# Scalar-engine ordering in the first mixer pass, and the carry scan reworked per batch with the sum on the vector engine

A Trainium2 kernel in raw Bass, reviewed for correctness before it was run.

## The reference

~~~python
import numpy as np
import jax
import jax.numpy as jnp
def _softmax(x, axis=-1):
    return jax.nn.softmax(x, axis=axis)
def _gelu(x):
    return jax.nn.gelu(x, approximate=True)
def _silu(x):
    return jax.nn.silu(x)
def _sigmoid(x):
    return jax.nn.sigmoid(x)
def _layernorm(x, axis=-1, eps=1e-05):
    m = jnp.mean(x, axis=axis, keepdims=True)
    v = jnp.var(x, axis=axis, keepdims=True)
    return (x - m) / jnp.sqrt(v + eps)
def _scatter_add(tgt, idx, src, axis=0):
    return tgt.at[idx].add(src)
def _segment_sum(src, seg, n):
    return jax.ops.segment_sum(src, seg, n)
kernel_name = 'mk_seq_preln_d1_jaxref_r4_2e23f5'
def setup_inputs(seed: int=0):
    np.random.seed(seed)
    _w = jnp.asarray
    def _L0_attn_setup():
        import jax, jax.numpy as jnp
        import numpy as np
        B, T, D_MODEL, D_STATE = (8, 512, 256, 64)
        key = jax.random.key(seed)
        ks = jax.random.split(key, 10)
        def lecun(k, shape):
            fan_in = shape[0]
            return jax.random.normal(k, shape, dtype=jnp.float32) / jnp.sqrt(jnp.float32(fan_in))
        return {'x': jax.random.normal(ks[0], (B, T, D_MODEL), dtype=jnp.float32), 'W_in': lecun(ks[1], (D_MODEL, D_STATE)), 'b_in': jnp.zeros((D_STATE,), dtype=jnp.float32), 'W_gate': lecun(ks[2], (D_MODEL, D_MODEL)), 'b_gate': jnp.zeros((D_MODEL,), dtype=jnp.float32), 'W_out': lecun(ks[3], (D_MODEL, D_MODEL)), 'b_out': jnp.zeros((D_MODEL,), dtype=jnp.float32), 'A': lecun(ks[4], (D_STATE, D_STATE)) * 0.1, 'Bm': lecun(ks[5], (D_STATE, D_STATE)), 'C': lecun(ks[6], (D_MODEL, D_STATE)), 'D': lecun(ks[7], (D_MODEL, D_STATE))}
    _L0_attn_in = _L0_attn_setup()
    def _L0_ffn_setup():
        import jax, jax.numpy as jnp
        import numpy as np
        B, T, D, E = (4, 256, 256, 8)
        HD = 4 * D
        key = jax.random.key(seed)
        k1, k2, k3, k4 = jax.random.split(key, 4)
        std = 0.5 * D ** (-0.5)
        bound = 3.0 ** 0.5 * std
        x = jax.random.normal(k1, (B, T, D), dtype=jnp.float32)
        router_w = jax.random.normal(k2, (E, D), dtype=jnp.float32) * 0.02
        expert_fc = jax.random.uniform(k3, (E, D, HD), dtype=jnp.float32, minval=-bound, maxval=bound)
        expert_proj = jax.random.normal(k4, (E, D, HD), dtype=jnp.float32) * 0.02
        return {'x': x, 'router_w': router_w, 'expert_fc': expert_fc, 'expert_proj': expert_proj}
    _L0_ffn_in = _L0_ffn_setup()
    _d = {'L0_attn_x': _L0_attn_in['x'], 'L0_attn_W_in': _L0_attn_in['W_in'], 'L0_attn_b_in': _L0_attn_in['b_in'], 'L0_attn_W_gate': _L0_attn_in['W_gate'], 'L0_attn_b_gate': _L0_attn_in['b_gate'], 'L0_attn_W_out': _L0_attn_in['W_out'], 'L0_attn_b_out': _L0_attn_in['b_out'], 'L0_attn_A': _L0_attn_in['A'], 'L0_attn_Bm': _L0_attn_in['Bm'], 'L0_attn_C': _L0_attn_in['C'], 'L0_attn_D': _L0_attn_in['D'], 'L0_ffn_router_w': _L0_ffn_in['router_w'], 'L0_ffn_expert_fc': _L0_ffn_in['expert_fc'], 'L0_ffn_expert_proj': _L0_ffn_in['expert_proj']}
    _x0 = _d['L0_attn_x']
    _d['L0_attn_x'] = jax.random.normal(jax.random.fold_in(jax.random.key(seed), 1), (2, 2048, 256), dtype=_x0.dtype)
    del _x0
    return _d
def reference(L0_attn_x, L0_attn_W_in, L0_attn_b_in, L0_attn_W_gate, L0_attn_b_gate, L0_attn_W_out, L0_attn_b_out, L0_attn_A, L0_attn_Bm, L0_attn_C, L0_attn_D, L0_ffn_router_w, L0_ffn_expert_fc, L0_ffn_expert_proj):
    def _L0_attn_ref(x, W_in, b_in, W_gate, b_gate, W_out, b_out, A, Bm, C, D):
        import jax, jax.numpy as jnp
        import numpy as np
        B, T, D_MODEL, D_STATE = (8, 512, 256, 64)
        u = x @ W_in + b_in
        gate = jax.nn.sigmoid(x @ W_gate + b_gate)
        u_t_first = jnp.swapaxes(u, 0, 1)
        h0 = jnp.zeros((x.shape[0], A.shape[0]), dtype=x.dtype)
        def step(h, u_t):
            h = h @ A + u_t @ Bm
            return (h, h)
        _, hs = jax.lax.scan(step, h0, u_t_first)
        hs = jnp.swapaxes(hs, 0, 1)
        y = jnp.einsum('btn,dn->btd', hs, C) + jnp.einsum('btn,dn->btd', u, D)
        y = y * gate
        return y @ W_out + b_out
    def _L0_ffn_ref(x, router_w, expert_fc, expert_proj):
        import jax, jax.numpy as jnp
        import numpy as np
        B, T, D, E = (4, 256, 256, 8)
        HD = 4 * D
        logits = jnp.einsum('btd,ed->bte', x, router_w)
        probs = jax.nn.softmax(logits, axis=-1)
        expert_ids = jnp.argmax(probs, axis=-1)
        mask = jax.nn.one_hot(expert_ids, E, dtype=x.dtype)
        h = jnp.einsum('btd,edh->ebth', x, expert_fc)
        h = jnp.square(jax.nn.relu(h))
        out_e = jnp.einsum('ebth,edh->ebtd', h, expert_proj)
        output = jnp.einsum('ebtd,bte->btd', out_e, mask)
        return output
    x = L0_attn_x
    x = x + _L0_attn_ref(_layernorm(x, axis=-1), L0_attn_W_in, L0_attn_b_in, L0_attn_W_gate, L0_attn_b_gate, L0_attn_W_out, L0_attn_b_out, L0_attn_A, L0_attn_Bm, L0_attn_C, L0_attn_D)
    x = x + _L0_ffn_ref(_layernorm(x, axis=-1), L0_ffn_router_w, L0_ffn_expert_fc, L0_ffn_expert_proj)
    return x
_drawn_inputs = setup_inputs
def setup_inputs(seed=0):
    import zlib
    import numpy as np
    out = dict(_drawn_inputs(seed))
    spreads = {'L0_attn_b_in': (0.0, 0.1), 'L0_attn_b_gate': (0.0, 0.324), 'L0_attn_b_out': (0.0, 0.1)}
    factors = {}
    for name, (base, spread) in spreads.items():
        noise = np.random.default_rng([zlib.crc32(name.encode()), seed]).standard_normal(out[name].shape)
        drawn = base * np.exp(spread * noise) if base else spread * noise
        out[name] = jnp.asarray(drawn.astype(out[name].dtype))
    for name, factor in factors.items():
        out[name] = (out[name] * factor).astype(out[name].dtype)
    return out
~~~

## The kernel before

This version passed the check below.

Parts that the change does not touch are left out, as marked.

~~~python
from contextlib import ExitStack
import concourse.bass as bass
from concourse import mybir
ALU = mybir.AluOpType
ACT = mybir.ActivationFunctionType
F32 = mybir.dt.float32
F32R = mybir.dt.float32r
I32 = mybir.dt.int32
U32 = mybir.dt.uint32
AX_X = mybir.AxisListType.X
P = 128
def ssm_moe_kernel(nc, x, w_in, b_in, w_gate, b_gate, w_out, b_out, a_mat, ab_t, b_mat, c_t, d_t,
                   router_t, fc, proj, out):
    NB, T, D = x.shape
    S = a_mat.shape[0]
    NE = router_t.shape[1]
    HD = fc.shape[3]
    KC = D // P
    HC = HD // P
    NJ = P
    L = T // NJ
    NR = NB * L
    NTOK = NB * T
    BC = NB * NJ
    ROW = D + 2
    TT = 2 * P
    NT = NTOK // TT + NE - 1
    NSLOT = 2 * (NT + 2)
    WC = KC * HD + HC * D
    EPS = 1e-5
    assert NB == 2 and KC == 2 and S == 64 and L == 16 and HC == 8 and NE == 8 and BC == TT
    x_rows = x.rearrange("b (j i) d -> j b i d", i=L)
    scratch = nc.dram_tensor("x1_rows", (NTOK + 1, ROW), F32, kind="Internal").ap()
    scratch_rows = scratch[0:NTOK, :].rearrange("(b j i) w -> j b i w", b=NB, i=L)
    with ExitStack() as ctx:
        def sem(name):
            return ctx.enter_context(nc.semaphore(name))
        def allocator(stack):
            def sb(name, shape, dt=F32):
                return stack.enter_context(nc.sbuf_tensor(name, shape, dt))
# ... lines 41 to 46 left out
        wl0 = sb("wl0", [P, WC], F32R)
        ident = sb("ident", [P, P])
        ones = sb("ones", [P, P])
        tri = sb("tri", [P, P])
# ... lines 51 to 85 left out
        sb = allocator(mixer)
        hu = sb("hu", [P, L, BC])
        xn = sb("xn", [P, 2, NB, D])
        xt_h = sb("xt_h", [P, 2, KC, BC], F32R)
        xt_l = sb("xt_l", [P, 2, KC, BC], F32R)
        x2t = sb("x2t", [P, 2, KC, BC])
        u_rows = sb("u_rows", [S, 2, BC])
        yg = sb("yg", [P, 2, KC, BC])
        w_in_s = sb("w_in_s", [P, KC, 2 * S])
        w_in_h = sb("w_in_h", [P, KC, 2 * S], F32R)
# ... lines 96 to 110 left out
        pow_t = sb("pow_t", [S, 4, S])
        carry_w = sb("carry_w", [S, 10, S])
        carry_t = sb("carry_t", [S, 5, S])
        chunk_w = sb("chunk_w", [S, L, S])
# ... lines 115 to 121 left out
        rstd = sb("rstd", [P, L, NB])
        sums_t = sb("sums_t", [P, NB, S])
        carry = sb("carry", [S, 2, NB, NJ])
        stats2 = sb("stats2", [P, 2, NB, 6])
        mv2 = sb("mv2", [P, 2, NB, 2])
# ... lines 127 to 136 left out
        bank = [ctx.enter_context(nc.psum_tensor(f"bank{n}", [P, 512], F32)) for n in range(6)]
        bank67 = ctx.enter_context(nc.psum_tensor("bank67", [P, 2, 512], F32))
# ... lines 139 to 160 left out
        s_ecp = sem("s_ecp")
        s_cmm = sem("s_cmm")
        s_ccp = sem("s_ccp")
        s_bias = sem("s_bias")
        s_h = sem("s_h")
# ... lines 166 to 207 left out
        QI = L // 4
        R_COUNT = 15
        NWL = 16 * 13
        HALF = WC // 2
# ... lines 212 to 216 left out
        def _(sp):
# ... lines 218 to 226 left out
            sp.dma_start(w_gate_s[:], w_gate.rearrange("(k p) s -> p k s", p=P)).then_inc(s_wl, 16)
            with nc.allow_non_contiguous_dma(reason="bias vectors"):
                for n in range(2):
                    sp.dma_start(b_in_s[n * S:(n + 1) * S, :],
# ... lines 231 to 241 left out
            for q in range(4):
                sp.wait_ge(s_nm, (q + 1) * QI)
                sp.wait_ge(s_rc, (q + 1) * QI)
                sp.dma_start(scratch_rows[:, :, q * QI:(q + 1) * QI, :],
                             rows[:, :, q * QI:(q + 1) * QI, :]).then_inc(s_st, 16)
            with sp.Fori(0, NE - 1) as e:
                sp.wait_ge(s_wsp, e + 1)
                sp.wait_ge(s_wsd, e + 1)
# ... lines 250 to 254 left out
        def _(pool):
# ... lines 256 to 258 left out
            pool.dma_start(scratch[NTOK:NTOK + 1, :], zero_row[:]).then_inc(s_out, 32)
            pool.affine_select(out=ident[:], in_=ones[:], compare_op=ALU.is_equal, fill=0.0, base=0,
                               pattern=[[-1, P]], channel_multiplier=1).then_inc(s_const, 1)
            pool.wait_ge(s_const, 3)
            pool.tensor_copy(powers[:, L, :], ident[0:S, 0:S]).then_inc(s_const, 1)
            pool.memset(eps_s[:], EPS).then_inc(s_const, 1)
            pool.affine_select(out=tri[:], in_=ones[:], compare_op=ALU.is_gt, fill=0.0, base=0,
                               pattern=[[1, P]], channel_multiplier=-1).then_inc(s_const, 1)
            pool.iota(prefer[:], pattern=[[-1, NE]], base=NE, channel_multiplier=0,
                      allow_small_or_imprecise_dtypes=True).then_inc(s_const, 1)
            pool.iota(lane[:], pattern=[[1, P]], base=0, channel_multiplier=0,
                      allow_small_or_imprecise_dtypes=True).then_inc(s_const, 1)
            pool.iota(token[:], pattern=[[1, L], [T, NB]], base=-NTOK, channel_multiplier=L,
                      allow_small_or_imprecise_dtypes=True).then_inc(s_const, 1)
            pool.wait_ge(s_wl, NWL)
            pool.tensor_scalar(w_in_h[:], w_in_s[:], 1.0, 0.0, ALU.mult, ALU.add).then_inc(s_split, 1)
            pool.tensor_scalar(w_gate_h[:], w_gate_s[:], 1.0, 0.0, ALU.mult, ALU.add).then_inc(s_split, 1)
            pool.wait_ge(s_split, 2)
            pool.tensor_tensor(w_in_l[:], w_in_s[:], w_in_h[:].bitcast(F32), ALU.subtract).then_inc(s_split, 1)
            pool.tensor_tensor(w_gate_l[:], w_gate_s[:], w_gate_h[:].bitcast(F32), ALU.subtract).then_inc(s_split, 1)
            def split_weights(par, nth):
                wait_apart(pool, (s_raw, (nth + 1) * 32))
                for n in range(2):
                    c = slice(n * HALF, (n + 1) * HALF)
                    pool.tensor_scalar(wh[par][:, c], wraw[:, c], 1.0, 0.0, ALU.mult, ALU.add).then_inc(s_wsh, 1)
                pool.wait_ge(s_wsh, (nth + 1) * 2)
                c = slice(HALF, WC)
                pool.tensor_tensor(wl[par][:, c], wraw[:, c], wh[par][:, c].bitcast(F32),
                                   ALU.subtract).then_inc(s_wsp, 1)
            with pool.Fori(0, L) as i:
                pool.wait_ge(s_xn, i + 1)
                for b in range(NB):
                    row = rows[:, b, bass.ds(i, 1), 0:D].rearrange("p o d -> p (o d)")
                    last = pool.tensor_tensor(row, row, b_out_s[:], ALU.add)
                last.then_inc(s_bias, 1)
            split_weights(0, 0)
# ... lines 295 to 304 left out
            def store(t):
                pool.tensor_copy(id_out[:], ids[:, bass.ds(t * 2, 2)]).then_inc(s_odc, 1)
                wait_apart(pool, (s_odc, t + 1), (s_res, t + 2))
                for h in range(2):
                    pool.indirect_dma_start(out[:, :], bass.IndirectOffsetOnAxis(ap=id_out[:, h:h + 1], axis=0),
                                            result[:, h, :], None, bounds_check=NTOK - 1, oob_is_err=False) \
                        .then_inc(s_out, 16)
            fetch(0)
# ... lines 313 to 318 left out
            def run_tiles(first, end):
                with pool.Fori(first, end) as t:
                    pool.wait_ge(s_xe, t + 2)
                    fetch(t + 2)
                    pool.wait_ge(s_out, t * 32 + 32)
                    store(t)
            with pool.Fori(0, NE // 2 - 1) as q:
                for par in range(2):
                    e = q * 2 + par
                    first, end = expert_tiles(e)
                    pool.wait_ge(s_pj, first + 1)
                    split_weights(1 - par, e + 1)
                    run_tiles(first, end)
            first, end = expert_tiles(NE - 2)
            pool.wait_ge(s_pj, first + 1)
            split_weights(1, NE - 1)
            run_tiles(first, end)
            first, end = expert_tiles(NE - 1)
            run_tiles(first, end)
            pool.wait_ge(s_out, end * 32 + 32)
        @block.scalar
        def _(act):
            def copies(n, pairs):
                act.wait_ge(s_pmm, n)
                for dst, src in pairs:
                    last = act.copy(dst, src)
                last.then_inc(s_pcp, 1)
            for n, m in enumerate((1, 2, 4, 8)):
                new = bank[5][0:S, 0:m * S]
                pairs = [(powers[:, L - 2 * m:L - m, :].rearrange("p k s -> p (k s)"), new),
                         (pow_t[:, n, :], bank[2][0:S, 0:S])]
                if m == 8:
                    pairs.append((carry_w[:, 0, :], bank[5][0:S, 0:S]))
                copies(n + 1, pairs)
            copies(5, [(chunk_w[:, 0:8, :].rearrange("p k s -> p (k s)"), bank[0][0:S, :]),
                       (chunk_w[:, 8:16, :].rearrange("p k s -> p (k s)"), bank[1][0:S, :])])
            for r in range(3):
                copies(6 + 2 * r, [(carry_w[:, 3 * r + 1, :], bank[5][0:S, 0:S]),
                                   (carry_t[:, 2 * r, :], bank[2][0:S, 0:S])])
                pairs = [(carry_w[:, 3 * r + 2:3 * r + 4, :].rearrange("p k s -> p (k s)"), bank[5][0:S, 0:2 * S])]
                if r < 2:
                    pairs.append((carry_t[:, 2 * r + 1, :], bank[2][0:S, 0:S]))
                copies(7 + 2 * r, pairs)
            act.wait_ge(s_const, 5)
            act.wait_ge(s_stat, 6)
            act.activation(std[:], var[:], ACT.Sqrt, bias=eps_s[:, 0:1]).then_inc(s_std, 1)
            act.wait_ge(s_wl, NWL)
            def block_a(i, par, free):
                act.wait_ge(s_xt, i + 1)
                if free:
                    act.wait_ge(s_g, i - 1)
                act.copy(xt_h[:, par, :, :].rearrange("p k c -> p (k c)"), bank[par][:, :]).then_inc(s_xth, 1)
                act.wait_ge(s_u, i + 1)
                if free:
                    act.wait_ge(s_e, i - 1)
                act.activation(u_rows[:, par, :], bank[2][0:S, 0:BC], ACT.Identity, bias=b_in_s[0:S, 0:1])
                act.activation(hu[S:2 * S, bass.ds(i, 1), :].rearrange("p o c -> p (o c)"), bank[2][S:2 * S, 0:BC],
                               ACT.Identity, bias=b_in_s[S:2 * S, 0:1]).then_inc(s_us, 1)
                act.wait_ge(s_g, i + 1)
                for m in range(KC):
                    last = act.activation(gate[:, m, bass.ds(i, 1), :].rearrange("p o c -> p (o c)"),
                                          bank[3 + par][:, m * BC:(m + 1) * BC], ACT.Sigmoid,
                                          bias=b_gate_s[:, m:m + 1])
                last.then_inc(s_gs, 1)
            block_a(0, 0, False)
            block_a(1, 1, False)
            with act.Fori(1, L // 2) as q:
                for par in range(2):
                    block_a(q * 2 + par, par, True)
            def block_b(i, par, upto=4 * L):
                if upto == 4 * L or upto < L - 1:
                    act.wait_ge(s_h, i + 1)
                    act.copy(hu[0:S, bass.ds(i + 1, 1), 0:NJ].rearrange("p o c -> p (o c)"),
                             bank[2][0:S, 0:NJ]).then_inc(s_hs0, 1)
                if upto == 4 * L or 1 <= upto < L + 1:
                    act.wait_ge(s_mv, i)
                    if upto >= 3:
                        act.wait_ge(s_rc, i - 2)
                    act.activation(std2[:, 1 - par, :], mv2[:, 1 - par, :, 1], ACT.Sqrt,
                                   bias=eps_s[:, 0:1]).then_inc(s_std2, 1)
                if upto == 4 * L or 3 <= upto < L + 3:
                    act.wait_ge(s_xt2, i - 2)
                    if upto >= 5:
                        act.wait_ge(s_lg, i - 4)
                    act.copy(x2t[:, 1 - par, :, :].rearrange("p k c -> p (k c)"),
                             bank[1 - par][:, :]).then_inc(s_x2s, 1)
            for i in range(6):
                block_b(i, i % 2, i)
            with act.Fori(3, L // 2 - 1) as q:
                for par in range(2):
                    block_b(q * 2 + par, par)
            for i in range(L - 2, L + 3):
                block_b(i, i % 2, i)
            act.wait_ge(s_rt, 2)
            act.activation(prob[:], prob[:], ACT.Exp).then_inc(s_exp, 1)
            def high_x(t):
                act.wait_ge(s_xet, t + 1)
                act.copy(xe_h[:].rearrange("p k c -> p (k c)"), bank[4][:, :]).then_inc(s_xeh, 1)
            act.wait_ge(s_ids, 1)
            high_x(0)
            with act.Fori(0, NE) as e:
                first = act.value_load(bounds[0:1, bass.ds(e, 1)], min_val=0, max_val=NT - 1)
                end = act.value_load(bounds[0:1, bass.ds(e + 1, 1)], min_val=1, max_val=NT)
                with act.Fori(first, end) as t:
                    def square(c):
                        act.wait_ge(s_relu, t * HC + (c + 1))
                        act.activation(hid_h[:, c, :], relu_s[:, c % 4, :], ACT.Square).then_inc(s_sqh, 1)
                    for c in range(HC):
                        act.wait_ge(s_fc, t * HC + (c + 1))
                        if c >= 4:
                            act.wait_ge(s_sqs, t * HC + (c - 3))
                        else:
                            act.wait_ge(s_xel, t + 1)
                        act.activation(relu_s[:, c % 4, :], bank[c % 4][:, 0:TT], ACT.Relu).then_inc(s_relu, 1)
# ... lines 433 to 437 left out
        def _(pe):
            def three_pass(dst, lhs, rhs, start, stop):
                pe.matmul(dst, lhs[1], rhs[0], start=start, stop=False)
                pe.matmul(dst, lhs[0], rhs[1], start=False, stop=False)
                return pe.matmul(dst, lhs[0], rhs[0], start=False, stop=stop)
            def one(dst, lhs, rhs):
                return pe.matmul(dst, lhs, rhs, start=True, stop=True)
            pe.wait_ge(s_ab, 32)
            at, bt = ab_t_s[:, 0:S], ab_t_s[:, S:2 * S]
# ... lines 447 to 457 left out
            for r in range(3):
                b1, b2 = carry_w[:, 3 * r, :], carry_w[:, 3 * r + 1, :]
                t2 = carry_t[:, 2 * r, :]
                if r:
# ... lines 462 to 464 left out
                pe.wait_ge(s_pcp, 6 + 2 * r)
                last = one(bank[5][0:S, 0:2 * S], t2, carry_w[:, 3 * r:3 * r + 2, :].rearrange("p k s -> p (k s)"))
                if r < 2:
                    last = one(bank[2][0:S, 0:S], b2, t2)
# ... lines 469 to 471 left out
            one(bank[3][:, 0:D], ab_t_s[:], c_t_s[:]).then_inc(s_yc, 1)
            def turn(src, par, done):
                for k in range(KC):
                    for b in range(NB):
                        last = pe.transpose(bank[par][:, k * BC + b * NJ:k * BC + (b + 1) * NJ],
                                            src[:, par, b, k * P:(k + 1) * P], ident[:])
                last.then_inc(done, 1)
            def turn_a(i, par, free):
                pe.wait_ge(s_xn, i + 1)
                if free:
                    pe.wait_ge(s_xtl, i - 1)
                turn(xn, par, s_xt)
            def block_a(i, par, nth):
                pe.wait_ge(s_xtl, i + 1)
                xs = lambda k: (xt_h[:, par, k, :], xt_l[:, par, k, :])
                if nth:
                    pe.wait_ge(s_us, i)
                for k in range(KC):
                    last = three_pass(bank[2][:, 0:BC], (w_in_h[:, k, :], w_in_l[:, k, :]), xs(k), k == 0, k == KC - 1)
                last.then_inc(s_u, 1)
                if nth >= 2:
                    pe.wait_ge(s_gs, i - 1)
                for m in range(KC):
                    for k in range(KC):
                        w = (w_gate_h[:, k, m * P:(m + 1) * P], w_gate_l[:, k, m * P:(m + 1) * P])
                        last = three_pass(bank[3 + par][:, m * BC:(m + 1) * BC], w, xs(k), k == 0, k == KC - 1)
                last.then_inc(s_g, 1)
                pe.wait_ge(s_us, i + 1)
                for b in range(NB):
                    last = pe.matmul(bank67[:, b, 0:S], u_rows[:, par, b * NJ:(b + 1) * NJ],
                                     chunk_w[:, bass.ds(i, 1), :].rearrange("p o s -> p (o s)"),
                                     start=(nth == 0), stop=(nth == L - 1))
                last.then_inc(s_e, 1)
            pe.wait_ge(s_split, 4)
            pe.wait_ge(s_pcp, 11)
            turn_a(0, 0, False)
            turn_a(1, 1, False)
            pe.wait_ge(s_ycs, 2)
            block_a(0, 0, 0)
            turn_a(2, 0, True)
            block_a(1, 1, 1)
            with pe.Fori(1, L // 2 - 1) as q:
                for par in range(2):
                    i = q * 2 + par
                    turn_a(i + 1, 1 - par, True)
                    block_a(i, par, 2)
            turn_a(L - 1, 1, True)
            block_a(L - 2, 0, L - 2)
            block_a(L - 1, 1, L - 1)
            pe.wait_ge(s_ecp, 1)
            for b in range(NB):
                last = pe.transpose(bank[0][0:S, b * NJ:(b + 1) * NJ], sums_t[:, b, :], ident[:])
            last.then_inc(s_cmm, 1)
            for r in range(4):
                pe.wait_ge(s_ccp, r + 1)
                dst = bank[1 - r % 2][0:S, 0:BC]
                pe.matmul(dst, ident[0:S, 0:S], carry[:, r % 2, :, :].rearrange("p b j -> p (b j)"),
                          start=True, stop=False)
                dst = dst.rearrange("p (b j) -> p b j", b=NB)
                terms = range(1, 4 if r < 3 else 2)
                for k in terms:
                    far = k * 4 ** r
                    last = pe.matmul(dst[:, :, far:], carry_w[:, 3 * r + k - 1, :],
                                     carry[:, r % 2, :, 0:NJ - far], start=False, stop=(k == terms[-1]))
                last.then_inc(s_cmm, 1)
            def block_b(i, par, upto=4 * L):
                live = lambda lo, hi: upto == 4 * L or lo <= upto < hi
                if live(0, L - 1):
                    if upto == 0:
                        pe.wait_ge(s_ccp, 5)
                    else:
                        pe.wait_ge(s_hs0, i)
                        pe.wait_ge(s_hs1, i)
                    for b, dst in enumerate((bank[2][0:S, 0:NJ], bank67[0:S, 1, 0:NJ])):
                        last = one(dst, step_w[:], hu[:, bass.ds(i, 1), b * NJ:(b + 1) * NJ]
                                   .rearrange("p o c -> p (o c)"))
                    last.then_inc(s_h, 1)
                if live(0, L):
                    if upto == L - 1:
                        pe.wait_ge(s_hs0, i)
                        pe.wait_ge(s_hs1, i)
                    if upto >= 2:
                        pe.wait_ge(s_yg, i - 1)
                    for m in range(KC):
                        last = one(bank[3 + par][:, m * BC:(m + 1) * BC], ycat[:, m * P:(m + 1) * P],
                                   hu[:, bass.ds(i, 1), :].rearrange("p o c -> p (o c)"))
                    last.then_inc(s_y, 1)
                if live(1, L + 1):
                    pe.wait_ge(s_yg, i)
                    if upto >= 2:
                        pe.wait_ge(s_x1, i - 1)
                    for b in range(NB):
                        for m in range(KC):
                            last = pe.matmul(bank[5][:, b * D:(b + 1) * D], yg[:, 1 - par, m, b * NJ:(b + 1) * NJ],
                                             w_out_s[:, m, :], start=(m == 0), stop=(m == KC - 1))
                    last.then_inc(s_o, 1)
                if live(3, L + 3):
                    pe.wait_ge(s_xn2, i - 2)
                    if upto >= 5:
                        pe.wait_ge(s_x2s, i - 4)
                    turn(xn, 1 - par, s_xt2)
                if live(4, L + 4):
                    pe.wait_ge(s_x2s, i - 3)
                    for b in range(NB):
                        for k in range(KC):
                            last = pe.matmul(bank67[:, 0, bass.ds(i * (NB * NE) + (b * NE - 4 * NB * NE), NE)],
                                             x2t[:, par, k, b * NJ:(b + 1) * NJ], router_s[:, k, :],
                                             start=(k == 0), stop=(k == KC - 1))
                    last.then_inc(s_lg, 1)
            pe.wait_ge(s_ycs, 2)
            for i in range(6):
                block_b(i, i % 2, i)
            with pe.Fori(3, L // 2 - 1) as q:
                for par in range(2):
                    block_b(q * 2 + par, par)
# ... lines 587 to 598 left out
            def turn_x(t):
                pe.wait_ge(s_xe, t + 1)
                for k in range(KC):
                    for h in range(2):
                        last = pe.transpose(bank[4][:, k * TT + h * P:k * TT + (h + 1) * P],
                                            xe[:, h, k * P:(k + 1) * P], ident[:])
                last.then_inc(s_xet, 1)
            pe.wait_ge(s_ids, 1)
            pe.sem_inc(s_pj, 1)
            turn_x(0)
            with pe.Fori(0, NE // 2) as q:
                for par in range(2):
                    e = q * 2 + par
                    first = pe.value_load(bounds[0:1, bass.ds(e, 1)], min_val=0, max_val=NT - 1)
                    end = pe.value_load(bounds[0:1, bass.ds(e + 1, 1)], min_val=1, max_val=NT)
                    wait_apart(pe, (s_wsp, e + 1), (s_wsd, e + 1))
                    with pe.Fori(first, end) as t:
                        def hidden(c):
                            if c >= 4:
# ... lines 618 to 643 left out
        def _(dve):
            for q in range(4):
                dve.wait_ge(s_x[q], 16 * NB)
                with dve.Fori(q * QI, (q + 1) * QI) as i:
                    for b in range(NB):
                        last = dve.bn_stats(stats[:, bass.ds(i, 1), b, :].rearrange("p o s -> p (o s)"),
                                            rows[:, b, bass.ds(i, 1), 0:D].rearrange("p o d -> p (o d)"))
                    last.then_inc(s_bn0, 1)
            dve.wait_ge(s_bn0, L)
            dve.tensor_tensor(mean_sum[:], stats[:, :, :, 1], stats[:, :, :, 4], ALU.add).then_inc(s_stat, 1)
            dve.tensor_tensor(mean_dif[:], stats[:, :, :, 1], stats[:, :, :, 4], ALU.subtract).then_inc(s_stat, 1)
            dve.tensor_tensor(var_sum[:], stats[:, :, :, 2], stats[:, :, :, 5], ALU.add).then_inc(s_stat, 1)
            dve.wait_ge(s_stat, 3)
            dve.tensor_scalar(neg_mean[:], mean_sum[:], -0.5, None, ALU.mult).then_inc(s_stat, 1)
# ... lines 658 to 660 left out
            dve.scalar_tensor_tensor(out=var[:], in0=var_sum[:], scalar=1.0 / D, in1=mean_dif[:],
                                     op0=ALU.mult, op1=ALU.add).then_inc(s_stat, 1)
            dve.wait_ge(s_std, 1)
            dve.reciprocal(rstd[:], std[:]).then_inc(s_stat, 1)
            dve.wait_ge(s_yc, 1)
            dve.tensor_copy(ycat[0:S, :], bank[3][0:S, 0:D]).then_inc(s_ycs, 1)
            dve.tensor_tensor(ycat[S:2 * S, :], bank[3][S:2 * S, 0:D], d_t_s[S:2 * S, :], ALU.add).then_inc(s_ycs, 1)
            dve.wait_ge(s_stat, 7)
            def norm1(i, par, free):
                if free:
                    dve.wait_ge(s_xt, i - 1)
                for b in range(NB):
                    last = dve.tensor_scalar(xn[:, par, b, :],
                                             rows[:, b, bass.ds(i, 1), 0:D].rearrange("p o d -> p (o d)"),
                                             neg_mean[:, bass.ds(i, 1), b], rstd[:, bass.ds(i, 1), b],
                                             ALU.add, ALU.mult)
                last.then_inc(s_xn, 1)
            def low1(i, par):
                dve.wait_ge(s_xth, i + 1)
                dve.tensor_tensor(xt_l[:, par, :, :].rearrange("p k c -> p (k c)"), bank[par][:, :],
                                  xt_h[:, par, :, :].rearrange("p k c -> p (k c)").bitcast(F32),
                                  ALU.subtract).then_inc(s_xtl, 1)
            norm1(0, 0, False)
            norm1(1, 1, False)
            low1(0, 0)
            norm1(2, 0, True)
            low1(1, 1)
            with dve.Fori(1, L // 2 - 1) as q:
                for par in range(2):
                    i = q * 2 + par
                    norm1(i + 1, 1 - par, True)
                    low1(i, par)
            norm1(L - 1, 1, True)
            low1(L - 2, 0)
            low1(L - 1, 1)
            dve.memset(hu[0:S, 0, 0:1], 0.0)
            dve.memset(hu[0:S, 0, NJ:NJ + 1], 0.0)
            dve.wait_ge(s_e, L)
            dve.tensor_copy(sums_t[:], bank67[:, :, 0:S]).then_inc(s_ecp, 1)
            dve.wait_ge(s_cmm, 1)
            dve.tensor_copy(carry[:, 0, :, :].rearrange("p b j -> p (b j)"), bank[0][0:S, 0:BC]).then_inc(s_ccp, 1)
            for r in range(4):
                dve.wait_ge(s_cmm, r + 2)
                src = bank[1 - r % 2][0:S, 0:BC]
                if r < 3:
                    dve.tensor_copy(carry[:, 1 - r % 2, :, :].rearrange("p b j -> p (b j)"), src).then_inc(s_ccp, 1)
            dve.tensor_copy(hu[0:S, 0, :].rearrange("p (b j) -> p b j", b=NB)[:, :, 1:NJ],
                            src.rearrange("p (b j) -> p b j", b=NB)[:, :, 0:NJ - 1]).then_inc(s_ccp, 1)
            def low_weights(par, nth):
                dve.wait_ge(s_wsh, nth * 2 + 1)
                dve.tensor_tensor(wl[par][:, 0:HALF], wraw[:, 0:HALF], wh[par][:, 0:HALF].bitcast(F32),
                                  ALU.subtract).then_inc(s_wsd, 1)
            def block_b(i, par, upto=4 * L):
                live = lambda lo, hi: upto == 4 * L or lo <= upto < hi
                if live(0, L - 1):
                    dve.wait_ge(s_h, i + 1)
                    dve.tensor_copy(hu[0:S, bass.ds(i + 1, 1), NJ:BC].rearrange("p o c -> p (o c)"),
                                    bank67[0:S, 1, 0:NJ]).then_inc(s_hs1, 1)
                if live(0, L):
                    dve.wait_ge(s_y, i + 1)
                    if upto >= 2:
                        dve.wait_ge(s_o, i - 1)
                    dve.tensor_tensor(yg[:, par, :, :], bank[3 + par][:, :].rearrange("p (m c) -> p m c", m=KC),
                                      gate[:, :, bass.ds(i, 1), :].rearrange("p m o c -> p m (o c)"),
                                      ALU.mult).then_inc(s_yg, 1)
                if live(2, L + 2):
                    dve.wait_ge(s_std2, i - 1)
                    dve.reciprocal(rows[:, :, bass.ds(i - 2, 1), D + 1].rearrange("p b o -> p (b o)"),
                                   std2[:, par, :]).then_inc(s_rc, 1)
                    dve.wait_ge(s_rc, i - 1)
                    if upto >= 4:
                        dve.wait_ge(s_xt2, i - 3)
                    for b in range(NB):
                        row = rows[:, b, bass.ds(i - 2, 1), :].rearrange("p o w -> p (o w)")
                        last = dve.tensor_scalar(xn[:, par, b, :], row[:, 0:D], row[:, D:D + 1],
                                                 row[:, D + 1:D + 2], ALU.add, ALU.mult)
                    last.then_inc(s_xn2, 1)
                if live(1, L + 1):
                    dve.wait_ge(s_o, i)
                    dve.wait_ge(s_bias, i)
                    x1 = rows[:, :, bass.ds(i - 1, 1), 0:D].rearrange("p b o d -> p b (o d)")
                    dve.tensor_tensor(x1, bank[5][:, :].rearrange("p (b d) -> p b d", b=NB), x1,
                                      ALU.add).then_inc(s_x1, 1)
                    wait_apart(dve, (s_x1, i))
                    for b in range(NB):
# ... lines 746 to 755 left out
            for i in range(6):
                block_b(i, i % 2, i)
                if i == 0:
                    low_weights(0, 0)
            with dve.Fori(3, L // 2 - 1) as q:
                for par in range(2):
                    block_b(q * 2 + par, par)
# ... lines 763 to 778 left out
            dve.wait_ge(s_exp, 1)
            link(dve.tensor_reduce(rsum[:], prob[:], AX_X, ALU.add))
            link(dve.reciprocal(rmax[:], rsum[:]))
            link(dve.tensor_tensor(pick[:], prob[:], over_e(rmax[:]), ALU.mult))
# ... lines 783 to 786 left out
            link(dve.tensor_tensor(onehot[:], pick[:], over_e(rmax[:]), ALU.is_equal))
            src = onehot
            for n, far in enumerate((1, 2, 4, 8, 16)):
                dst = count[1 - n % 2]
                dve.tensor_copy(dst[:, 0:far, :], src[:, 0:far, :])
                link(dve.tensor_tensor(dst[:, far:, :], src[:, far:, :], src[:, 0:NR - far, :], ALU.add))
                src = dst
            assert chain[0] == R_COUNT
            dve.wait_ge(s_cnt, 1)
            link(dve.tensor_scalar(tiles_i[:], bank[1][:, 0:NE], float(TT - 1), None, ALU.add))
            link(dve.tensor_single_scalar(pos_i[:, 0:NE], tiles_i[:], TT.bit_length() - 1, ALU.logical_shift_right))
            link(dve.tensor_scalar(tiles[:], pos_i[:, 0:NE], 1.0, None, ALU.max))
            es = tiles
            for n, far in enumerate((1, 2, 4)):
                dst = ends[n % 2]
                dve.tensor_copy(dst[:, 0:far], es[:, 0:far])
                link(dve.tensor_tensor(dst[:, far:], es[:, far:], es[:, 0:NE - far], ALU.add))
                es = dst
            dve.memset(bounds[:, 0:1], 0)
            dve.tensor_copy(bounds[:, 1:NE + 1], es[:])
            link(dve.tensor_tensor(ends[1][:], es[:], tiles[:], ALU.subtract))
            link(dve.scalar_tensor_tensor(out=base[:], in0=ends[1][:], scalar=float(TT), in1=bank[0][:, 0:NE],
                                          op0=ALU.mult, op1=ALU.add))
            link(dve.tensor_tensor(pick[:], src[:], over_r(base[:]), ALU.add))
            link(dve.tensor_tensor(prob[:], pick[:], onehot[:], ALU.mult))
            link(dve.tensor_reduce(rsum[:], prob[:], AX_X, ALU.add))
            link(dve.tensor_scalar(pos_i[:], rsum[:], -1.0, None, ALU.add))
            dve.tensor_single_scalar(lo_i[:], pos_i[:], P - 1, ALU.bitwise_and)
            link(dve.tensor_single_scalar(hi_i[:], pos_i[:], P.bit_length() - 1, ALU.logical_shift_right))
# ... lines 816 to 826 left out
            dve.wait_ge(s_slot, 1)
            dve.tensor_scalar(ids[:], bank[2][:, 0:NSLOT], float(NTOK), None, ALU.add).then_inc(s_ids, 1)
            def prepare(t):
                dve.wait_ge(s_in, t * 32 + 32)
                dve.tensor_copy(kept[:, bass.ds(t % 2, 1), :, :].rearrange("p o h d -> p (o h) d"),
                                fetched[:, :, 0:D])
                for h in range(2):
                    last = dve.tensor_scalar(xe[:, h, :], fetched[:, h, 0:D], fetched[:, h, D:D + 1],
                                             fetched[:, h, D + 1:D + 2], ALU.add, ALU.mult)
                last.then_inc(s_xe, 1)
            def low_x(t):
# ... lines 838 to 843 left out
            def run_tiles(first, end):
                with dve.Fori(first, end) as t:
                    def low_square(c):
                        dve.wait_ge(s_sqs, t * HC + (c + 1))
# ... lines 848 to 850 left out
                    for c in range(HC):
                        dve.wait_ge(s_relu, t * HC + (c + 1))
                        dve.wait_ge(*((s_sql, t * HC + (c - 3)) if c >= 4 else (s_xel, t + 1)))
                        dve.tensor_tensor(sq_s[:, c % 4, :], relu_s[:, c % 4, :], relu_s[:, c % 4, :],
                                          ALU.mult).then_inc(s_sqs, 1)
# ... lines 856 to 864 left out
                    dve.tensor_tensor(result, bank67[:, :, 0:D],
                                      kept[:, bass.ds(t % 2, 1), :, :].rearrange("p o h d -> p (o h) d"),
                                      ALU.add).then_inc(s_res, 1)
            dve.wait_ge(s_ids, 1)
            dve.sem_inc(s_res, 1)
            prepare(0)
            low_x(0)
            with dve.Fori(0, NE // 2 - 1) as q:
                for par in range(2):
                    e = q * 2 + par
# ... lines 875 to 882 left out
def kernel(**inputs):
    import numpy as _np
    import concourse.bacc as _bacc
    from concourse import mybir as _mybir
    from concourse.bass_utils import run_bass_kernel_spmd as _run
    g = {k: _np.asarray(v) for k, v in inputs.items()}
    fc = g["L0_ffn_expert_fc"]
    pj = g["L0_ffn_expert_proj"]
    ne, d, hd = fc.shape
    lay = {
        "x_in": g["L0_attn_x"],
# ... lines 894 to 907 left out
    }
    nc = _bacc.Bacc("TRN2", target_bir_lowering=False, num_devices=1)
    arrays, args = {}, []
    for name, a in lay.items():
        a = _np.ascontiguousarray(a)
        arrays[f"{name}_dram"] = a
        args.append(nc.dram_tensor(f"{name}_dram", a.shape, _mybir.dt.from_np(a.dtype), kind="ExternalInput").ap())
    nb, t, d = lay["x_in"].shape
    args.append(nc.dram_tensor("out_dram", (nb * t, d), _mybir.dt.float32, kind="ExternalOutput").ap())
    ssm_moe_kernel(nc, *args)
# ... lines 918 to 920 left out
~~~

## The change

The scalar engine's rounding copy of the next transposed block is moved ahead of the current block's sigmoids, so that the vector engine can form the low half and the tensor engine can start the next block sooner. The radix-4 carry scan is split by batch, one PSUM bank each, so that matmuls for one batch overlap evacuation of the other. The identity matmul that carried the old value into each round is dropped. The vector engine now copies the unchanged head of the carry and adds the old value to the matmul result while evacuating it, with the last round written straight into the shifted `hu` slot.

~~~diff
--- before.py
+++ after.py
@@ -362,30 +362,36 @@
             act.wait_ge(s_const, 5)
             act.wait_ge(s_stat, 6)
             act.activation(std[:], var[:], ACT.Sqrt, bias=eps_s[:, 0:1]).then_inc(s_std, 1)
             act.wait_ge(s_wl, NWL)
-            def block_a(i, par, free):
+            def high1(i, par, free):
                 act.wait_ge(s_xt, i + 1)
                 if free:
                     act.wait_ge(s_g, i - 1)
                 act.copy(xt_h[:, par, :, :].rearrange("p k c -> p (k c)"), bank[par][:, :]).then_inc(s_xth, 1)
+            def block_a(i, par, free, more=True):
                 act.wait_ge(s_u, i + 1)
                 if free:
                     act.wait_ge(s_e, i - 1)
                 act.activation(u_rows[:, par, :], bank[2][0:S, 0:BC], ACT.Identity, bias=b_in_s[0:S, 0:1])
                 act.activation(hu[S:2 * S, bass.ds(i, 1), :].rearrange("p o c -> p (o c)"), bank[2][S:2 * S, 0:BC],
                                ACT.Identity, bias=b_in_s[S:2 * S, 0:1]).then_inc(s_us, 1)
+                if more:
+                    high1(i + 1, 1 - par, free or par == 1)
                 act.wait_ge(s_g, i + 1)
                 for m in range(KC):
                     last = act.activation(gate[:, m, bass.ds(i, 1), :].rearrange("p o c -> p (o c)"),
                                           bank[3 + par][:, m * BC:(m + 1) * BC], ACT.Sigmoid,
                                           bias=b_gate_s[:, m:m + 1])
                 last.then_inc(s_gs, 1)
+            high1(0, 0, False)
             block_a(0, 0, False)
             block_a(1, 1, False)
-            with act.Fori(1, L // 2) as q:
+            with act.Fori(1, L // 2 - 1) as q:
                 for par in range(2):
                     block_a(q * 2 + par, par, True)
+            block_a(L - 2, 0, True)
+            block_a(L - 1, 1, True, more=False)
             def block_b(i, par, upto=4 * L):
                 if upto == 4 * L or upto < L - 1:
                     act.wait_ge(s_h, i + 1)
                     act.copy(hu[0:S, bass.ds(i + 1, 1), 0:NJ].rearrange("p o c -> p (o c)"),
@@ -519,27 +525,23 @@
             block_a(L - 2, 0, L - 2)
             block_a(L - 1, 1, L - 1)
             pe.wait_ge(s_ecp, 1)
             for b in range(NB):
-                last = pe.transpose(bank[0][0:S, b * NJ:(b + 1) * NJ], sums_t[:, b, :], ident[:])
-            last.then_inc(s_cmm, 1)
+                pe.transpose(bank[b][0:S, 0:NJ], sums_t[:, b, :], ident[:]).then_inc(s_cmm, 1)
             for r in range(4):
-                pe.wait_ge(s_ccp, r + 1)
-                dst = bank[1 - r % 2][0:S, 0:BC]
-                pe.matmul(dst, ident[0:S, 0:S], carry[:, r % 2, :, :].rearrange("p b j -> p (b j)"),
-                          start=True, stop=False)
-                dst = dst.rearrange("p (b j) -> p b j", b=NB)
                 terms = range(1, 4 if r < 3 else 2)
-                for k in terms:
-                    far = k * 4 ** r
-                    last = pe.matmul(dst[:, :, far:], carry_w[:, 3 * r + k - 1, :],
-                                     carry[:, r % 2, :, 0:NJ - far], start=False, stop=(k == terms[-1]))
-                last.then_inc(s_cmm, 1)
+                for b in range(NB):
+                    pe.wait_ge(s_ccp, r * NB + b + 1)
+                    for k in terms:
+                        far = k * 4 ** r
+                        last = pe.matmul(bank[b][0:S, far:NJ], carry_w[:, 3 * r + k - 1, :],
+                                         carry[:, r % 2, b, 0:NJ - far], start=(k == 1), stop=(k == terms[-1]))
+                    last.then_inc(s_cmm, 1)
             def block_b(i, par, upto=4 * L):
                 live = lambda lo, hi: upto == 4 * L or lo <= upto < hi
                 if live(0, L - 1):
                     if upto == 0:
-                        pe.wait_ge(s_ccp, 5)
+                        pe.wait_ge(s_ccp, 5 * NB)
                     else:
                         pe.wait_ge(s_hs0, i)
                         pe.wait_ge(s_hs1, i)
                     for b, dst in enumerate((bank[2][0:S, 0:NJ], bank67[0:S, 1, 0:NJ])):
@@ -696,17 +698,26 @@
             dve.memset(hu[0:S, 0, 0:1], 0.0)
             dve.memset(hu[0:S, 0, NJ:NJ + 1], 0.0)
             dve.wait_ge(s_e, L)
             dve.tensor_copy(sums_t[:], bank67[:, :, 0:S]).then_inc(s_ecp, 1)
-            dve.wait_ge(s_cmm, 1)
-            dve.tensor_copy(carry[:, 0, :, :].rearrange("p b j -> p (b j)"), bank[0][0:S, 0:BC]).then_inc(s_ccp, 1)
+            for b in range(NB):
+                dve.wait_ge(s_cmm, b + 1)
+                dve.tensor_copy(carry[:, 0, b, :], bank[b][0:S, 0:NJ]).then_inc(s_ccp, 1)
             for r in range(4):
-                dve.wait_ge(s_cmm, r + 2)
-                src = bank[1 - r % 2][0:S, 0:BC]
-                if r < 3:
-                    dve.tensor_copy(carry[:, 1 - r % 2, :, :].rearrange("p b j -> p (b j)"), src).then_inc(s_ccp, 1)
-            dve.tensor_copy(hu[0:S, 0, :].rearrange("p (b j) -> p b j", b=NB)[:, :, 1:NJ],
-                            src.rearrange("p (b j) -> p b j", b=NB)[:, :, 0:NJ - 1]).then_inc(s_ccp, 1)
+                for b in range(NB):
+                    near = carry[:, r % 2, b, :]
+                    far = 4 ** r
+                    if r < 3:
+                        dst = carry[:, 1 - r % 2, b, :]
+                        dve.tensor_copy(dst[:, 0:far], near[:, 0:far])
+                    else:
+                        dst = hu[0:S, 0, b * NJ + 1:(b + 1) * NJ]
+                        near = near[:, 0:NJ - 1]
+                        dve.tensor_copy(dst[:, 0:far], near[:, 0:far])
+                    dve.wait_ge(s_cmm, (r + 1) * NB + b + 1)
+                    width = near.shape[1]
+                    dve.tensor_tensor(dst[:, far:width], bank[b][0:S, far:width], near[:, far:width],
+                                      ALU.add).then_inc(s_ccp, 1)
             def low_weights(par, nth):
                 dve.wait_ge(s_wsh, nth * 2 + 1)
                 dve.tensor_tensor(wl[par][:, 0:HALF], wraw[:, 0:HALF], wh[par][:, 0:HALF].bitcast(F32),
                                   ALU.subtract).then_inc(s_wsd, 1)
~~~

## The check

The check is the build for the chip, then a run in the instruction-level simulator with its race detector on. The run must end, and the outputs must be finite and agree with the reference within bounds. The ways it can end:

A. it passes
B. a data race: two accesses to the same memory (SBUF, PSUM or DRAM) that nothing orders, a PSUM bank conflict among them
C. a semaphore race: a wait that different increments can meet, or an increment or clear that is not ordered with a wait and can change what the wait sees
D. deadlock or hang: instructions wait on each other for ever, whether the build finds the cycle, the simulator stops, or the run times out
E. NaN or inf turns up in an output or on the way
F. wrong values: finite, but they differ from the reference by more than the check allows
G. a read of memory that was never written or still holds another tile's data, or an access out of bounds
H. the build refuses the kernel: no space, an operand or instruction that the hardware rules do not allow, or a check of the builder such as low-precision accumulation
I. the chip stops the program with an error

## The review, before the run

**Scalar engine reorder.** `high1(i + 1, ...)` waits `s_xt >= i + 2`. The tensor engine runs `turn_a(i + 1)` before `block_a(i)` for every i from 0 to 14, so that wait is met before `s_u` reaches i+1. No cycle appears.
- Trips: `high1` runs for 0, then 1 and 2 from the two peeled blocks, 3 to 14 from the loop, and 15 from `block_a(L - 2, ...)`. That makes 16 increments of `s_xth`, and `low1(15)` needs 16.
- `xt_h` reuse: `high1(i)` for i >= 2 waits `s_g >= i - 1`, so the matmuls of block i-2 are done. `low1(i-2)` is ordered through `turn_a`'s wait on `s_xtl`. `free or par == 1` is False only for i = 1, a first use.
- - Banks: the copy reads `bank[1 - par]` while the tensor engine writes `bank[3 + par]`, `bank67` or, in `turn_a(i + 2)`, `bank[par]`. Safe.
- Gate banks: `s_gs >= i - 1` still covers the sigmoid of block i-2. At the start of `block_b`, sigmoid 14 precedes the 16th `s_us`, and sigmoid 15 precedes the first `s_hs0`.

**Carry scan counts.** `s_cmm` is 1 and 2 from the transposes, then 2(r+1)+b+1 after round r, batch b. The vector engine waits `(r + 1) * NB + b + 1`, which matches. `s_ccp` is 1 and 2 from the first copies and ends at 10, which matches `5 * NB`. Each semaphore has one incrementing engine.

**PSUM.** Batch b uses only `bank[b]`. Each round's `start=(k == 1)` matmul waits `s_ccp >= r * NB + b + 1`, so the previous evacuation of that bank is over. The k=1 output covers `far:NJ`, and k=2 and k=3 address subsets of it, so they add onto set bits. The head columns are not read from PSUM.

**Values.** Rounds use distances 1, 2, 3, then 4, 8, 12, then 16, 32, 48, then 64, with `carry_w` indices 0 to 9. Head copy plus add equals the former identity term. In the last round width is 127, and `hu` column j+1 receives carry j. Shapes are correct and each add has one PSUM input.

**Same-engine reads of `carry`.** Formerly only the tensor engine read `carry`, after a wait on `s_ccp`. Now the vector engine reads its own output in `dve.tensor_copy(dst[:, 0:far], near[:, 0:far])`, and this stands before `dve.wait_ge(s_cmm, ...)`.

For r=0, b=0 it reads `carry[:, 0, 0, 0:1]`, written by the first evacuation copy (`s_ccp` = 1). The only wait in between is `s_cmm >= 2`. That is the second transpose, which waits for no `s_ccp`, so nothing proves that write complete.

For r=1, b=0 it reads `carry[:, 1, 0, 0:4]`, whose add raised `s_ccp` to 3. The latest wait is `s_cmm >= 4`, and the matmul behind it waited only for `s_ccp >= 2`. The gap recurs for every round and batch.

The later `tensor_tensor` is ordered: its wait passes through the matmul that waited for exactly the right `s_ccp`. Only the head copy is exposed.

The Trainium skill's page "VectorE: DVE Perf Modes" says the drain does not make a same-engine read-after-write safe, and that it needs a semaphore, although one intervening operation removed the effect when measured. Here at least one operation always intervenes.

The rest of the kernel nevertheless waits on its own semaphores: `dve.wait_ge(s_stat, 3)` guards `mean_sum` with two operations between, `dve.wait_ge(s_rc, i - 1)` follows the reciprocal, and every `link` does the same. A detector that orders accesses by semaphores would report the head copy. The simulated values would still be right.

Least trust: the head copy in the scan loop. A wait on `s_ccp >= r * NB + b + 1` before it would close the gap.

Chances: A 19, B 74, C 2, D 1, E 0.5, F 1.5, G 1, H 0.5, I 0.5.

Forecast: B.

## The result

The version failed with a data race.

~~~text
RaceCondition: Single-core race (core 0)
READ(carry) without proper synchronization with prior op WRITE(carry) which is DVE instruction #93, but this READ is only synchronized with DVE instructions through #92.
Prior Instruction I-2115 : DVE TensorCopy wait:S[s_cmm]>=1 out=[dt.float32@carry_set:[[512, 64], [1, 128]]] in=[dt.float32@bank0_set:[[512, 64], [1, 128]]]  update:S[s_ccp]++1
Current Instruction I-2118 : DVE TensorCopy out=[dt.float32@carry_set+256:[[512, 64], [1, 1]]] in=[dt.float32@carry_set:[[512, 64], [1, 1]]] 
~~~

## The repair

A later version passed the same check. Against the failing version:

~~~diff
--- before.py
+++ after.py
@@ -700,18 +700,19 @@
             dve.wait_ge(s_e, L)
             dve.tensor_copy(sums_t[:], bank67[:, :, 0:S]).then_inc(s_ecp, 1)
             for b in range(NB):
                 dve.wait_ge(s_cmm, b + 1)
                 dve.tensor_copy(carry[:, 0, b, :], bank[b][0:S, 0:NJ]).then_inc(s_ccp, 1)
             for r in range(4):
                 for b in range(NB):
                     near = carry[:, r % 2, b, :]
                     far = 4 ** r
+                    dve.wait_ge(s_ccp, r * NB + b + 1)
                     if r < 3:
                         dst = carry[:, 1 - r % 2, b, :]
                         dve.tensor_copy(dst[:, 0:far], near[:, 0:far])
                     else:
                         dst = hu[0:S, 0, b * NJ + 1:(b + 1) * NJ]
                         near = near[:, 0:NJ - 1]
                         dve.tensor_copy(dst[:, 0:far], near[:, 0:far])
                     dve.wait_ge(s_cmm, (r + 1) * NB + b + 1)
                     width = near.shape[1]
~~~

## Why

**The fault.** The new scan makes the vector engine read `carry`, which it also writes. The first evacuation, `dve.tensor_copy(carry[:, 0, b, :], bank[b][0:S, 0:NJ]).then_inc(s_ccp, 1)`, raises `s_ccp`. The head copy in the loop below, `dve.tensor_copy(dst[:, 0:far], near[:, 0:far])`, stands before any wait that depends on that increment. In the version before, the vector engine only wrote `carry`. Only the tensor engine read it, after `pe.wait_ge(s_ccp, r + 1)`.

**Which instructions the message names.**
- A row of `carry`, shaped `[S, 2, NB, NJ]`, holds 2 × 2 × 128 = 512 elements. That is the step printed for dimension 0.
- I-2115 waits for `s_cmm` >= 1 and writes 128 columns at offset 0 from `bank0`. It is the b = 0 evacuation into `carry[:, 0, 0, :]`.
- I-2118 writes one column at +256, which is `carry[:, 1, 0, 0]`, and reads one column at offset 0. With `far = 4 ** 0 = 1`, it is the head copy of r = 0, b = 0.

**Why nothing orders them.**
1. Before I-2118 the vector engine has waited for `s_cmm` >= 1 and then >= 2, once in each turn of the evacuation loop.
2. The two transposes raise those values. The last wait before them on the tensor engine is `pe.wait_ge(s_ecp, 1)`, met by the `sums_t` copy.
3. So these waits prove the `sums_t` copy finished, and nothing later on the vector engine. The message agrees: the read is synchronized "only ... through #92", while the write is #93. That #92 is the `sums_t` copy follows from code order; the tool does not name it.

**Later trips.** The gap is not limited to the first trip. The head copy of (r, b) needs the increment that takes `s_ccp` to r·2 + b + 1. For r = 1, b = 0 that is 3. The latest wait before it is `s_cmm` >= 4, raised by a matmul that had waited only for `s_ccp` >= 2. The result prints one report, for the first trip, so the others rest on the code.

The `tensor_tensor` was already ordered. Its wait for `s_cmm` >= (r+1)·2 + b + 1 passes through a matmul that waited for exactly `s_ccp` >= r·2 + b + 1.

**The repair.** One line is added before the head copy: `dve.wait_ge(s_ccp, r * NB + b + 1)`. For r = 0 the two evacuations raise the values 1 and 2. For r ≥ 1 the add of (r−1, b) raises `s_ccp` to 2 + (r−1)·2 + b + 1 = r·2 + b + 1. The wait therefore names the last writer of `near`.

That writer always stands earlier in the vector engine's own program, so the wait adds no cycle between engines. The head columns of `near`, written by an earlier head copy that carries no increment, precede that add on the same in-order engine. The repaired version passed, so the checker accepts this.

It is a cure. The read now starts after the write has signalled completion, and nothing was switched off. The repair diff shows no other change in the part printed.

**What has nothing to do with it.** The scalar engine's `high1` reorder, the per-batch PSUM banks, `start=(k == 1)` and `pe.wait_ge(s_ccp, 5 * NB)` all stayed in the version that passed. The identity matmul stayed dropped as well: dropping it is why the vector engine now reads `carry`, but it needed no undoing.

**Not settled.** No run shows whether the failing version's values were wrong, or whether a wait before the first head copy alone would have moved the report to a later one (not run).

## On a chip

The Trainium skill's page "VectorE: DVE Perf Modes" reports stale same-engine reads on trn2 between two consecutive vector operations with no semaphore, and says that one intervening operation removed the effect. In this code at least one vector operation always lies between the write and the head copy, for example the b = 1 evacuation before I-2118. Visible harm is therefore unlikely by that measurement, but it is not excluded, and no chip run is shown.

## The review in hindsight

The review named the fault, the line and the letter. The step that decided it was asking what the vector engine's last wait actually proves. It followed `s_cmm >= 2` back to "the second transpose, which waits for no `s_ccp`". That is the pair the tool reported, r = 0, b = 0. It then repeated the count for r = 1, b = 0, and separated the exposed head copy from the `tensor_tensor`, which the matmul's own wait already covered. The wait it proposed is the repair's line.

It also did not let the measured effect of an intervening operation count as an ordering. It compared the new code with the kernel's habit at `dve.wait_ge(s_stat, 3)` and `dve.wait_ge(s_rc, i - 1)`.

Two statements go further than the evidence. "every `link` does the same" concerns a helper whose body is among the lines left out. "The simulated values would still be right" was not run.

## What to carry to other kernels

When a change makes an engine read a buffer that it formerly only wrote, look for a wait that depends on the increment of that write or of a later compute instruction of the same engine, or for an explicit drain, even though both instructions sit in one queue. Trace each wait before the read that another engine met back through that engine: about the reader's own earlier writes, it proves no more than what that engine had itself waited for, directly or through others. Place the wait before the first read of the buffer, not just before the main operation, because a small head or edge copy ahead of it is exposed too.
